# Per-tile ordering of the accumulating scatters in the expert stage, with the buffer-reuse waits that go with it

A Trainium2 kernel in raw Bass, reviewed for correctness before it was run.

## The reference

~~~python
import numpy as np
import jax
import jax.numpy as jnp
def _softmax(x, axis=-1):
    return jax.nn.softmax(x, axis=axis)
def _gelu(x):
    return jax.nn.gelu(x, approximate=True)
def _silu(x):
    return jax.nn.silu(x)
def _sigmoid(x):
    return jax.nn.sigmoid(x)
def _layernorm(x, axis=-1, eps=1e-05):
    m = jnp.mean(x, axis=axis, keepdims=True)
    v = jnp.var(x, axis=axis, keepdims=True)
    return (x - m) / jnp.sqrt(v + eps)
def _scatter_add(tgt, idx, src, axis=0):
    return tgt.at[idx].add(src)
def _segment_sum(src, seg, n):
    return jax.ops.segment_sum(src, seg, n)
kernel_name = 'mk_sandwich_d1_jaxref_r4_a9de32'
def setup_inputs(seed: int=0):
    np.random.seed(seed)
    _w = jnp.asarray
    def _L0_attn_setup():
        import jax, jax.numpy as jnp
        import numpy as np
        B, S, D, H = (2, 512, 512, 16)
        HD = D // H
        SCALE = 1.0 / np.sqrt(D).astype(np.float32)
        key = jax.random.key(seed)
        k1, k2, k3 = jax.random.split(key, 3)
        x = jax.random.normal(k1, (B, S, D), dtype=jnp.float32)
        W_qkv = jax.random.normal(k2, (3 * D, D), dtype=jnp.float32) * (1.0 / np.sqrt(D))
        W_proj = jax.random.normal(k3, (D, D), dtype=jnp.float32) * (1.0 / np.sqrt(D))
        return {'x': x, 'W_qkv': W_qkv, 'W_proj': W_proj}
    _L0_attn_in = _L0_attn_setup()
    def _L0_ffn_setup():
        import jax, jax.numpy as jnp
        import numpy as np
        B, S, D = (2, 512, 512)
        MOE_D = 352
        E = 16
        K = 6
        ALPHA = 0.001
        def _moe_forward(x, gate_w, w_gate, w_up, w_down):
            b, s, d = x.shape
            T = b * s
            h = x.reshape(T, d)
            logits = h @ gate_w.T
            scores = jax.nn.softmax(logits.astype(jnp.float32), axis=-1)
            topk_w, topk_idx = jax.lax.top_k(scores, K)
            cw = jnp.zeros((T, E), jnp.float32)
            cw = cw.at[jnp.arange(T)[:, None], topk_idx].add(topk_w)
            y = jnp.zeros((T, d), x.dtype)
            for e in range(E):
                g = h @ w_gate[e].T
                u = h @ w_up[e].T
                out = jax.nn.silu(g) * u @ w_down[e].T
                y = y + cw[:, e:e + 1].astype(x.dtype) * out
            counts = jnp.sum(jax.nn.one_hot(topk_idx.reshape(b, s * K), E, dtype=jnp.float32), axis=1)
            ce = counts * (E / (s * K))
            scores_bse = scores.reshape(b, s, E)
            aux = jnp.mean(jnp.sum(ce * scores_bse.mean(axis=1), axis=1)) * ALPHA
            return (y.reshape(b, s, d), aux)
        key = jax.random.key(seed)
        ks = jax.random.split(key, 5)
        sd = 1.0 / np.sqrt(D)
        sm = 1.0 / np.sqrt(MOE_D)
        return {'x': jax.random.normal(ks[0], (B, S, D), jnp.float32), 'gate_w': jax.random.normal(ks[1], (E, D), jnp.float32) * sd, 'w_gate': jax.random.normal(ks[2], (E, MOE_D, D), jnp.float32) * sd, 'w_up': jax.random.normal(ks[3], (E, MOE_D, D), jnp.float32) * sd, 'w_down': jax.random.normal(ks[4], (E, D, MOE_D), jnp.float32) * sm}
    _L0_ffn_in = _L0_ffn_setup()
    _d = {'L0_attn_x': _L0_attn_in['x'], 'L0_attn_W_qkv': _L0_attn_in['W_qkv'], 'L0_attn_W_proj': _L0_attn_in['W_proj'], 'L0_ffn_gate_w': _L0_ffn_in['gate_w'], 'L0_ffn_w_gate': _L0_ffn_in['w_gate'], 'L0_ffn_w_up': _L0_ffn_in['w_up'], 'L0_ffn_w_down': _L0_ffn_in['w_down']}
    _x0 = _d['L0_attn_x']
    _d['L0_attn_x'] = jax.random.normal(jax.random.fold_in(jax.random.key(seed), 1), (1, 2048, 512), dtype=_x0.dtype)
    del _x0
    return _d
def reference(L0_attn_x, L0_attn_W_qkv, L0_attn_W_proj, L0_ffn_gate_w, L0_ffn_w_gate, L0_ffn_w_up, L0_ffn_w_down):
    def _L0_attn_ref(x, W_qkv, W_proj):
        import jax, jax.numpy as jnp
        import numpy as np
        B, S, D, H = (2, 512, 512, 16)
        HD = D // H
        SCALE = 1.0 / np.sqrt(D).astype(np.float32)
        b, s, d = x.shape
        qkv = x @ W_qkv.T
        q, k, v = jnp.split(qkv, 3, axis=-1)
        q = q.reshape(b, s, H, HD).transpose(0, 2, 1, 3)
        k = k.reshape(b, s, H, HD).transpose(0, 2, 1, 3)
        v = v.reshape(b, s, H, HD).transpose(0, 2, 1, 3)
        attn = jnp.einsum('bhqd,bhkd->bhqk', q, k) * SCALE
        causal = jnp.tril(jnp.ones((s, s), dtype=bool))
        attn = jnp.where(causal[None, None], attn, -jnp.inf)
        probs = jax.nn.softmax(attn, axis=-1)
        out = jnp.einsum('bhqk,bhkd->bhqd', probs, v)
        out = out.transpose(0, 2, 1, 3).reshape(b, s, d)
        return out @ W_proj.T
    def _L0_ffn_ref(x, gate_w, w_gate, w_up, w_down):
        import jax, jax.numpy as jnp
        import numpy as np
        B, S, D = (2, 512, 512)
        MOE_D = 352
        E = 16
        K = 6
        ALPHA = 0.001
        def _moe_forward(x, gate_w, w_gate, w_up, w_down):
            b, s, d = x.shape
            T = b * s
            h = x.reshape(T, d)
            logits = h @ gate_w.T
            scores = jax.nn.softmax(logits.astype(jnp.float32), axis=-1)
            topk_w, topk_idx = jax.lax.top_k(scores, K)
            cw = jnp.zeros((T, E), jnp.float32)
            cw = cw.at[jnp.arange(T)[:, None], topk_idx].add(topk_w)
            y = jnp.zeros((T, d), x.dtype)
            for e in range(E):
                g = h @ w_gate[e].T
                u = h @ w_up[e].T
                out = jax.nn.silu(g) * u @ w_down[e].T
                y = y + cw[:, e:e + 1].astype(x.dtype) * out
            counts = jnp.sum(jax.nn.one_hot(topk_idx.reshape(b, s * K), E, dtype=jnp.float32), axis=1)
            ce = counts * (E / (s * K))
            scores_bse = scores.reshape(b, s, E)
            aux = jnp.mean(jnp.sum(ce * scores_bse.mean(axis=1), axis=1)) * ALPHA
            return (y.reshape(b, s, d), aux)
        y, _aux = _moe_forward(x, gate_w, w_gate, w_up, w_down)
        return y
    x = L0_attn_x
    x = x + _layernorm(_L0_attn_ref(_layernorm(x, axis=-1), L0_attn_W_qkv, L0_attn_W_proj), axis=-1)
    x = x + _layernorm(_L0_ffn_ref(_layernorm(x, axis=-1), L0_ffn_gate_w, L0_ffn_w_gate, L0_ffn_w_up, L0_ffn_w_down), axis=-1)
    return x
_drawn_inputs = setup_inputs
def setup_inputs(seed=0):
    import zlib
    import numpy as np
    out = dict(_drawn_inputs(seed))
    spreads = {}
    factors = {}
    for name, (base, spread) in spreads.items():
        noise = np.random.default_rng([zlib.crc32(name.encode()), seed]).standard_normal(out[name].shape)
        drawn = base * np.exp(spread * noise) if base else spread * noise
        out[name] = jnp.asarray(drawn.astype(out[name].dtype))
    for name, factor in factors.items():
        out[name] = (out[name] * factor).astype(out[name].dtype)
    return out
~~~

## The kernel before

This version failed with a data race:

~~~text
RaceCondition: Single-core race (core 0)
READ(acc_rows) without proper synchronization with prior op WRITE(acc_rows) that updates m_y_added to 48, but this READ only waited on m_y_added >= 32. Both are SDMA packets (numbered per (queue, engine) ring, over the whole run, in the order their producers registered them): prior is packet #12 on SWDGE queue 0 (qPoolDynamic) engine 11; current is packet #13 on SWDGE queue 0 (qPoolDynamic) engine 11: same ring (engine 11), but no packet from #12 up to (not including) #13 carries DMB, and a bit on the later packet itself orders nothing before it. Remedy: DMB on the earlier packet (or one betwe [cut]
Prior Instruction I-9375 :  PL DMACopy out=[dt.float32@acc_rows_set:[[512, 2176], [1, 512]]] in=[dt.float32@m_y_out_set+1024:[[2048, 128], [1, 512]], dt.int32@m_row_ids_set+2:[[8, 128], [1, 1]], R[Pool_last_index_9373]] queue=qPoolDynamic mode=Copy oob_is_err=True cce_op=AluOpType.add single_packet=False ant_dge_precooked=False  update:S[m_y_added]+=16
Current Instruction I-9378 :  PL DMACopy out=[dt.float32@acc_rows_set:[[512, 2176], [1, 512]]] in=[dt.float32@m_y_out_set+1536:[[2048, 128], [1, 512]], dt.int32@m_row_ids_set+3:[[8, 128], [1, 1]], R[Pool_last_index_9376]] queue=qPoolDynamic mode=Copy oob_is_err=True cce_op=AluOpType.add single_packet=False ant_dge_precooked=False  update:S[m_y_added]+=16
~~~

Parts that the change does not touch are left out, as marked.

~~~python
from contextlib import ExitStack
import numpy as np
import concourse.bass as bass
from concourse import mybir
F32 = mybir.dt.float32
F32R = mybir.dt.float32r
ALU = mybir.AluOpType
ACT = mybir.ActivationFunctionType
AX_X = mybir.AxisListType.X
P = 128
T, D, H = 2048, 512, 16
HD = D // H
E, F, TOPK = 16, 352, 6
KC = D // P
NT = T // P
NB = 512
NTB = T // NB
EPS = 1e-5
SCALE = float(1.0 / np.sqrt(D))
MASKED = -1e30
LOWEST = -3e38
VW = 2 * HD + 1
PIECE = 256
VPIECES = D // PIECE
QK_PIECES = 2 * D // PIECE
PIECE_UNITS = PIECE // P * NTB
CHUNKS = E * F // P
PAIRS = CHUNKS // 2
SPLITS = 6
GROUP = 32
NGROUPS = E * F // GROUP
GPE = F // GROUP
# ... lines 33 to 41 left out
def inside(t, offset, total):
    return not isinstance(t, int) or 0 <= t + offset < total
def f32(ap):
    return ap.bitcast(F32)
def one(ap, t):
    return ap[bass.ds(t, 1)].rearrange("a p d -> (a p) d")
def three_passes(nc, out, pairs, chunks, part=None):
    for c in part or range(chunks):
        a_hi, a_lo, b_hi, b_lo = pairs(c)
# ... lines 51 to 68 left out
def stage_embed_qkv(nc, x_dram, wqkv_dram, rows, v_all, ident, ln_consts, qk_dram, multi, head0_landed, parked, masks):
    with ExitStack() as ctx:
        sb = lambda n, s, d: ctx.enter_context(nc.sbuf_tensor(n, s, d))
        pb = lambda n, s: ctx.enter_context(nc.psum_tensor(n, s, F32))
        sem = lambda n: ctx.enter_context(nc.semaphore(n))
# ... lines 74 to 102 left out
        def slot_of(q):
            return (VPIECES + q) % 3
        def qk_units(eng, unit, before=lambda n: None):
            for q in range(QK_PIECES):
                for f in range(PIECE // P):
# ... lines 108 to 117 left out
        def _(sp):
# ... lines 119 to 123 left out
            def tile(t, k):
# ... lines 125 to 127 left out
                sp.wait_ge(xt_lo_done, t + 1)
                toks = bass.ds(t * P, P)
                sp.dma_start(f32(xT_hi[:, :, toks]), f32(xt_hi[:, k % 2])).then_inc(xT_copied[k % 2], 16)
                sp.dma_start(f32(xT_lo[:, :, toks]), f32(xt_lo[:, k % 2])).then_inc(xT_copied[k % 2], 16)
# ... lines 132 to 134 left out
            def park(n, k, q, f, tb):
                which, row = 1 - q // 2, (q % 2) * PIECE + f * P
                sp.wait_ge(unit_lo_done, n + 1)
                for part, src in enumerate((qk_hi, qk_lo)):
                    sp.dma_start(qk_dram[2 * which + part, row:row + P, bass.ds(tb * NB, NB)],
                                 f32(src[:, k, :])).then_inc(parked[k], 16)
            def first_head(n):
# ... lines 142 to 150 left out
        def _(pool):
# ... lines 152 to 159 left out
            def inverse_deviation(t, k):
                pool.wait_ge(aggr, t + 1)
                if inside(t, -1, NT):
                    pool.wait_ge(rstd_done, t)
                nc.gpsimd.tensor_tensor(veps[:], mv[:, k % 2, 1:2], ln_consts[:, 0:1], ALU.add).then_inc(veps_done, 1)
                pool.wait_ge(veps_done, t + 1)
                nc.gpsimd.tensor_tensor(rstd[:, k % 2], veps[:], ln_consts[:, 1:2], ALU.pow).then_inc(rstd_done, 1)
# ... lines 167 to 190 left out
        def _(act):
# ... lines 192 to 196 left out
            def high_parts(t, k):
# ... lines 198 to 203 left out
                if inside(t, -1, NT):
                    act.wait_ge(v_ready, t)
                    nc.scalar.activation(v_all[:, :, bass.ds(t - 1, 1), 0:HD].rearrange("p h a c -> p (h a) c"),
                                         vp[:, (k - 1) % 2, :].rearrange("p (h c) -> p h c", h=H),
                                         ACT.Copy).then_inc(v_hi_done, 1)
# ... lines 209 to 216 left out
        def _(dve):
# ... lines 218 to 229 left out
            def low_parts(t, k):
# ... lines 231 to 241 left out
                if inside(t, -1, NT):
                    dve.wait_ge(v_hi_done, t)
                    v_tile = v_all[:, :, bass.ds(t - 1, 1), :].rearrange("p h a c -> p (h a) c")
                    nc.vector.tensor_tensor(v_tile[:, :, HD:2 * HD],
                                            vp[:, (k - 1) % 2, :].rearrange("p (h c) -> p h c", h=H),
# ... lines 247 to 263 left out
        def _(pe):
# ... lines 265 to 286 left out
            def unit(n, k, q, f, tb):
# ... lines 288 to 291 left out
                if not isinstance(n, int) or n >= 2:
                    pe.wait_ge(unit_lo_done, n - 1)
                cols, toks = slice(f * P, (f + 1) * P), bass.ds(tb * NB, NB)
                three_passes(nc, qp[:, k, :],
                             lambda c: (w_hi[:, slot_of(q), c, cols], w_lo[:, slot_of(q), c, cols],
                                        xT_hi[:, c, toks], xT_lo[:, c, toks]), KC).then_inc(unit_ready, 1)
            qk_units(pe, unit)
S_TILES = [(j, kp, 2 * P * max(0, kp - 2 * j)) for j in range(NTB) for kp in range(2 * j + 2)]
NS = len(S_TILES)
J_FIRST = [next(t for t, s in enumerate(S_TILES) if s[0] == j) for j in range(NTB)]
J_LAST = [max(t for t, s in enumerate(S_TILES) if s[0] == j) for j in range(NTB)]
LAG = 4
RING = 5
PIECES = [(qb, kb) for qb in range(NT) for kb in range(qb // 4 + 1)]
NPC = len(PIECES)
QA = 12
NPC_A = sum(1 for qb, _ in PIECES if qb < QA)
PIECES_AT = (0, 0, 0, 0, 2, 3, 3, 3, 4, 1, 1, 2, 1, 3, 3, 3, 3, 3, 3, 2)
PIECES_AT_A = next(t for t in range(NS) if sum(PIECES_AT[:t]) >= NPC_A)
assert sum(PIECES_AT) == NPC and NS == len(PIECES_AT) and NS % RING == 0
SHARED_AT = {3: "max_b", 6: 3, 9: 0, 15: 1, 16: "max_a", 18: 2}
KQ_LOADS = 6
FW = VW + 1
HI_DVE, HI_DVE_LAST = {2, 3, 9, 17, 18}, {1, 2, 3, 4, 5, 7, 8, 9, 11, 13, 15, 17, 19}
LO_POOL, LO_POOL_LAST = set(range(NS)) - {0, 1, 7, 10, 17, 18}, {0, 4, 8, 10, 11, 12, 16, 18}
FIRST_AT = (0, 1, 2)
# ... lines 318 to 331 left out
def stage_attention(nc, rows, v_all, ident, qk_dram, multi, head0_landed, parked, masks, flat, wproj_dram, wgate_dram,
                    wproj_landed):
    with ExitStack() as ctx:
        sb = lambda n, s, d: ctx.enter_context(nc.sbuf_tensor(n, s, d))
        pb = lambda n, s: ctx.enter_context(nc.psum_tensor(n, s, F32))
        sem = lambda n: ctx.enter_context(nc.semaphore(n))
        K_ROWS, ROW_MAX = 3 * HD, 3 * HD
# ... lines 339 to 391 left out
        def _(sp):
            def load_head(h, p):
                for dst, parts in ((ks[p], (2, 3, 2)), (qs[p], (0, 0, 1))):
                    for n, part in enumerate(parts):
                        sp.dma_start(f32(dst[n * HD:(n + 1) * HD, :]),
                                     qk_dram[part, bass.ds(h * HD, HD), :]).then_inc(kq_landed[p], 16)
            def load_v(h, p):
                sp.dma_start(f32(vs[p][:]), f32(v_all[:, bass.ds(h, 1), :, :]).rearrange("p a t c -> p (a t) c")
                             ).then_inc(v_landed[p], 16)
            def send_max_a(p):
# ... lines 402 to 429 left out
        def _(pool):
            for p in range(2):
                nc.gpsimd.memset(f32(ks[p][ROW_MAX:ROW_MAX + 1, :]), 1.0).then_inc(ones_set, 1)
            def store_out(h, g, j):
                pool.wait_ge(out_read, g + 1)
                nc.gpsimd.tensor_tensor(o_sum[:], o_turned[:, :, 0:HD], o_turned[:, :, HD:2 * HD], ALU.add
                                        ).then_inc(out_summed, 1)
                pool.wait_ge(out_summed, g + 1)
                pool.wait_ge(recip_done, g + 1)
                nc.gpsimd.tensor_tensor(rows[:, NTB * j:NTB * (j + 1), bass.ds(h * HD, HD)], o_sum[:],
                                        recip[:].to_broadcast([P, NTB, HD]), ALU.mult
                                        ).then_inc(out_stored, 1)
# ... lines 442 to 484 left out
        def _(dve):
# ... lines 486 to 497 left out
            def maxima_out(h, part):
                dst, done = (max_rows, max_a_out) if part == "a" else (max_rows_b, max_b_out)
                dve.wait_ge(max_turned, h * 2 + (1 if part == "a" else 2))
                nc.vector.tensor_scalar(dst[:, :], shared[0:dst.shape[0], 0:P], -1.0, None, ALU.mult).then_inc(done, 1)
            def read_out(g):
                dve.wait_ge(out_turned, g + 1)
# ... lines 504 to 677 left out
ROUTED_EARLY = 2
I32 = mybir.dt.int32
F16 = mybir.dt.float16
ROWS_B = 2 * P
BLOCKS = (T * TOPK + E * (ROWS_B - 1)) // ROWS_B
TILES = 2 * BLOCKS
GU = KC * 2 * F
WCOLS = GU + 3 * D
HROW = D + E
SLOTS = T // P
NO_SLOT = E * SLOTS
HCH = ((0, 128), (128, 128), (256, 96))
W_PARTS = tuple((c * 2 * F, (c + 1) * 2 * F) for c in range(KC)) + tuple((GU + c * D, GU + (c + 1) * D) for c in range(3))
GU_PARTS = KC
DVE_PARTS, POOL_PARTS = (0, 2, 4), (1, 3, 5, 6)
DVE_GU, POOL_GU = 2, 2
BATCHES = ((0, 4), (4, 8), (8, 12), (12, 15), (15, 16))
ROUTE_AT = tuple(hi + 2 for _, hi in BATCHES)
ONEHOT_AT = {}
# ... lines 697 to 699 left out
STEPS = ONEHOT_AT[NT - 1] + 2
SPLIT_FROM = 9
def stage_project(nc, x_dram, w_landed, w_proj, w_gate, wexp_dram, rows, ident, ln_consts, h_dram, acc_dram, w_raw0,
                  w_hi0, w_lo0, ids, expert_of, column_of, chosen):
    with ExitStack() as ctx:
        sb = lambda n, s, d: ctx.enter_context(nc.sbuf_tensor(n, s, d))
        pb = lambda n, s: ctx.enter_context(nc.psum_tensor(n, s, F32))
        sem = lambda n: ctx.enter_context(nc.semaphore(n))
# ... lines 708 to 784 left out
        CONSTANTS = 15
        block = ctx.enter_context(nc.Block())
        @block.sync
        def _(sp):
# ... lines 789 to 791 left out
            sp.wait_ge(zeros_set, 1)
            sp.dma_start(acc_dram.rearrange("(n p) d -> p n d", p=P),
                         zeros[:, 0:D].unsqueeze(1).to_broadcast([P, NT + 1, D])).then_inc(cleared, 16)
            sp.dma_start(h_dram[T:T + P, :], zeros[:]).then_inc(cleared, 16)
# ... lines 796 to 813 left out
        def _(pool):
# ... lines 815 to 839 left out
            def inverse_deviation(t, which, j, aggr, done):
                pool.wait_ge(aggr, t + 1)
                if t:
                    pool.wait_ge(done, t)
                nc.gpsimd.tensor_tensor(veps[:, which], mv[:, which, j, 1:2], ln_consts[:, 0:1], ALU.add).then_inc(veps_done[which], 1)
                pool.wait_ge(veps_done[which], t + 1)
                nc.gpsimd.tensor_tensor(rstd[:, which, j], veps[:, which], ln_consts[:, 1:2], ALU.pow).then_inc(done, 1)
            for t in range(STEPS):
# ... lines 848 to 851 left out
                if t < NT:
                    pool.wait_ge(branch_ready, t + 1)
                    pool.wait_ge(x_landed[t % 4], 16 * (t // 4 + 1))
                    nc.gpsimd.tensor_tensor(rows[:, t, :], branch[:, t % 2, :], x_in[:, t % 4, :],
                                            ALU.add).then_inc(x1_ready, 1)
                if SPLIT_FROM <= t < SPLIT_FROM + len(W_PARTS):
                    i = t - SPLIT_FROM
# ... lines 859 to 907 left out
        def _(dve):
# ... lines 909 to 920 left out
            def route_batch(b):
# ... lines 922 to 949 left out
                dve.wait_ge(route, routed[0])
                nc.vector.tensor_scalar(mask[:, tiles], rest[:, tiles, 0:E], 0.0, None, ALU.is_lt).then_inc(mask_ready, 1)
                dve.wait_ge(mask_ready, b + 1)
                nc.vector.tensor_tensor(cw[:, tiles], scores[:, tiles, 0:E], mask[:, tiles], ALU.mult).then_inc(cw_ready, 1)
                then_route(nc.vector.reduce_sum(in_batch[:], mask[:, tiles].rearrange("p t e -> p e t"), AX_X))
                dve.wait_ge(route, routed[0])
                if b:
                    dve.wait_ge(earlier_ready, b)
                nc.vector.tensor_tensor(earlier[:, b + 1, :], earlier[:, b, :], in_batch[:], ALU.add).then_inc(earlier_ready, 1)
            def place_batch(b):
                lo, hi = BATCHES[b]
                n, tiles = hi - lo, slice(lo, hi)
                dve.wait_ge(rank_ready, b + 1)
                nc.vector.scalar_tensor_tensor(place[:, tiles], mask[:, tiles], float(-2 * T),
                                               rank_ps[:, 0:n * E].rearrange("p (t e) -> p t e", t=n),
                                               ALU.mult, ALU.add).then_inc(place_ready, 1)
                dve.wait_ge(place_ready, b + 1)
                then_route(nc.vector.tensor_scalar(group_of[:, tiles], place[:, tiles], 7, None, ALU.arith_shift_right))
                then_route(nc.vector.tensor_scalar(lane_of[:, tiles], place[:, tiles], P - 1, None, ALU.bitwise_and))
                dve.wait_ge(route, routed[0])
                if b == 0:
# ... lines 971 to 1039 left out
            then_table(nc.vector.reduce_sum(blocks[:], over[:], AX_X))
            then_table(nc.vector.tensor_scalar(blocks[:, 0:1], blocks[:, 0:1], 1.0, None, ALU.max))
            then_table(nc.vector.tensor_tensor_scan(ends[:, 1:E + 1], ones_row[:], blocks[:], 0.0, ALU.mult, ALU.add))
            dve.wait_ge(listed, NT)
            found = list_ps[:, 0:NO_SLOT]
            then_table(nc.vector.tensor_scalar(empty[:], found, 0.0, spare_id[:, 0:1], ALU.is_equal, ALU.mult))
            then_table(nc.vector.scalar_tensor_tensor(ids[:, 0:NO_SLOT], found, -1.0, empty[:], ALU.add, ALU.add))
            then_table(nc.vector.tensor_tensor(past[:], ends[:].unsqueeze(1).to_broadcast([P, BLOCKS, E + 1]),
                                               block_iota[:].unsqueeze(2).to_broadcast([P, BLOCKS, E + 1]), ALU.is_gt))
            then_table(nc.vector.reduce_sum(left[:], past[:, :, 1:E + 1], AX_X))
            then_table(nc.vector.tensor_scalar(left[:], left[:], 1.0, -1.0, ALU.max, ALU.mult))
            then_table(nc.vector.tensor_scalar(expert_of[:], left[:], float(E), None, ALU.add))
            then_table(nc.vector.tensor_tensor(chosen[:], past[:, :, 1:E + 1], past[:, :, 0:E], ALU.subtract))
            then_table(nc.vector.scalar_tensor_tensor(first_col[:], ends[:, 0:E], -2.0, expert_cols[:], ALU.mult, ALU.add))
            then_table(nc.vector.tensor_tensor(col_part[:], chosen[:], first_col[:].unsqueeze(1).to_broadcast([P, BLOCKS, E]),
                                               ALU.mult))
            then_table(nc.vector.reduce_sum(col_sum[:], col_part[:], AX_X))
            then_table(nc.vector.tensor_tensor(col_step[:].unsqueeze(2), block_cols[:].unsqueeze(2), past[:, :, E:E + 1],
                                               ALU.mult))
            then_table(nc.vector.scalar_tensor_tensor(column_of[:], col_sum[:], float(NO_SLOT), col_step[:], ALU.add, ALU.add))
        @block.tensor
        def _(pe):
# ... lines 1062 to 1137 left out
def stage_experts(nc, w_dram, h_dram, acc_dram, out_dram, rows, ident, ln_consts, w_raw0, w_hi0, w_lo0, ids, expert_of,
                  column_of, chosen, gathered):
    with ExitStack() as ctx:
        sb = lambda n, s, d: ctx.enter_context(nc.sbuf_tensor(n, s, d))
        pb = lambda n, s: ctx.enter_context(nc.psum_tensor(n, s, F32))
        sem = lambda n: ctx.enter_context(nc.semaphore(n))
# ... lines 1144 to 1151 left out
        at_lo = sb("m_at_lo", [P, 2, 3, P], F32R)
        y_out = sb("m_y_out", [P, 4, D], F32)
        picked = sb("m_picked", [P, 4, E], F32)
        share = sb("m_share", [P, 4, 1], F32)
        row_ids = sb("m_row_ids", [P, 4, 2], I32)
        st = sb("m_st", [P, 4, 6], F32)
        mv = sb("m_mv", [P, 4, 2], F32)
# ... lines 1159 to 1169 left out
        picked_done, share_done = sem("m_picked_done"), sem("m_share_done")
        g_ready, u_ready, gate_done, act_done = sem("m_g_ready"), sem("m_u_ready"), sem("m_gate_done"), sem("m_act_done")
        at_ready, at_hi_done, at_lo_done = sem("m_at_ready"), sem("m_at_hi_done"), sem("m_at_lo_done")
        y_ready, y_done, y_added = sem("m_y_ready"), sem("m_y_done"), sem("m_y_added")
        acc_landed = [sem(f"m_acc_landed{i}") for i in range(4)]
        stats, aggr, veps_done, rstd_done = sem("m_stats"), sem("m_aggr"), sem("m_veps_done"), sem("m_rstd_done")
        ln_ready, out_ready, out_stored = sem("m_ln_ready"), sem("m_out_ready"), sem("m_out_stored")
        block = ctx.enter_context(nc.Block())
        NDVE, NPOOL, NHI = len(DVE_PARTS), len(POOL_PARTS), len(W_PARTS)
        def blocks(step):
            for b in range(BLOCKS):
                step(b, b)
        def from_block(b, least):
            return not isinstance(b, int) or b >= least
        def landed(b, k):
            return (b - k % 2) * 8 + 16 * (k % 2)
        def final_tile(t):
            return w_raw[t // 8][:, (t % 8) * D:(t % 8 + 1) * D]
        @block.sync
        def _(sp):
            def load(b, k):
                e = sp.value_load(expert_of[0:1, bass.ds(b, 1)], min_val=0, max_val=E - 1)
                sp.dma_start(w_raw[k % 2][:], w_dram[bass.ds(e, 1)].rearrange("a p n -> (a p) n")
                             ).then_inc(w_landed[k % 2], 16)
            load(1, 1)
            load(2, 2)
            def step(b, k):
                if from_block(b, 1) and inside(b, 2, BLOCKS):
                    sp.wait_ge(w_lo_dve, b * NDVE)
                    sp.wait_ge(w_lo_pool, b * NPOOL)
                    load(b + 2, k + 2)
            blocks(step)
            sp.wait_ge(y_added, 32 * BLOCKS)
            sp.wait_ge(w_lo_dve, (BLOCKS - 1) * NDVE)
            sp.wait_ge(w_lo_pool, (BLOCKS - 1) * NPOOL)
            sp.wait_ge(y_ready, TILES)
            for t in range(NT):
                sp.dma_start(final_tile(t), acc_dram[t * P:(t + 1) * P, :]).then_inc(acc_landed[t % 4], 16)
            for t in range(NT):
                sp.wait_ge(out_ready, t + 1)
                sp.dma_start(out_dram[t], rows[:, t, :]).then_inc(out_stored, 16)
            sp.wait_ge(out_stored, 16 * NT)
        @block.gpsimd
        def _(pool):
            def gather(b, k):
                if from_block(b, 2):
                    pool.wait_ge(ht_ready, b * 2 - 2)
                    pool.wait_ge(share_done, b * 2 - 2)
                if from_block(b, 4):
                    pool.wait_ge(y_added, b * 32 - 96)
                col = pool.value_load(column_of[0:1, bass.ds(b, 1)], min_val=0, max_val=NO_SLOT)
                nc.gpsimd.tensor_copy(row_ids[:, k % 4, :], ids[:, bass.ds(col, 2)]).then_inc(ids_ready, 1)
                pool.wait_ge(ids_ready, b + 1)
                for h in range(2):
                    nc.gpsimd.indirect_dma_start(
                        gathered[:, k % 2 * 2 + h, :], None, h_dram,
                        bass.IndirectOffsetOnAxis(ap=row_ids[:, k % 4, h:h + 1], axis=0)).then_inc(h_landed[k % 2], 16)
            def scatter(b, k):
                pool.wait_ge(y_done, b * 2 + 2)
                if from_block(b, 1):
                    pool.wait_ge(y_added, b * 32)
                for h in range(2):
                    nc.gpsimd.indirect_dma_start(
                        acc_dram, bass.IndirectOffsetOnAxis(ap=row_ids[:, k % 4, h:h + 1], axis=0),
                        y_out[:, k % 2 * 2 + h, :], None, compute_op=ALU.add).then_inc(y_added, 16)
            def low(b, k, n):
                a, z = W_PARTS[POOL_PARTS[n]]
                pool.wait_ge(w_hi_done, b * NHI + (POOL_PARTS[n] + 1 - NHI))
                nc.gpsimd.tensor_tensor(w_lo[k % 2][:, a:z], w_raw[k % 2][:, a:z], f32(w_hi[k % 2][:, a:z]),
                                        ALU.subtract).then_inc(w_lo_pool, 1)
            gather(0, 0)
            gather(1, 1)
            def step(b, k):
                if inside(b, 1, BLOCKS):
                    for n in range(POOL_GU):
                        low(b + 1, k + 1, n)
                if inside(b, 2, BLOCKS):
                    gather(b + 2, k + 2)
                if from_block(b, 1):
                    scatter(b - 1, k - 1)
                if inside(b, 1, BLOCKS):
                    for n in range(POOL_GU, NPOOL):
                        low(b + 1, k + 1, n)
            blocks(step)
            scatter(BLOCKS - 1, BLOCKS - 1)
            for q in range(NT // 4):
                pool.wait_ge(aggr, 4 * q + 4)
                nc.gpsimd.tensor_scalar(veps[:], mv[:, :, 1:2], EPS, None, ALU.add).then_inc(veps_done, 1)
                pool.wait_ge(veps_done, q + 1)
                nc.gpsimd.tensor_tensor(rstd[:], veps[:], ln_consts[:, 1:2].to_broadcast([P, 4]).unsqueeze(2),
                                        ALU.pow).then_inc(rstd_done, 1)
                for t in range(4 * q, 4 * q + 4):
                    pool.wait_ge(ln_ready, t + 1)
                    nc.gpsimd.tensor_tensor(rows[:, t, :], rows[:, t, :], final_tile(t), ALU.add).then_inc(out_ready, 1)
        @block.scalar
        def _(act):
            def high_part(t, k):
                act.wait_ge(ht_ready, t + 1)
                if from_block(t, 2):
                    act.wait_ge(u_ready, t - 1)
                nc.scalar.activation(ht_hi[:, k % 2].rearrange("p c q -> p (c q)"), ht_ps[:], ACT.Copy).then_inc(ht_hi_done, 1)
            def silu(t, k):
                act.wait_ge(g_ready, t + 1)
                if from_block(t, 2):
                    act.wait_ge(act_done, t - 1)
                nc.scalar.activation(gate[:, k % 2, :], gp[:, 0:F], ACT.Silu).then_inc(gate_done, 1)
            def hidden_high(t, k):
                act.wait_ge(at_ready, t + 1)
                if from_block(t, 2):
                    act.wait_ge(y_ready, t - 1)
                nc.scalar.activation(at_hi[:, k % 2, 0:2].rearrange("p c q -> p (c q)"), at_ps[:, 0:2 * P],
                                     ACT.Copy).then_inc(at_hi_done, 1)
                nc.scalar.activation(at_hi[0:96, k % 2, 2], at_ps[0:96, 2 * P:3 * P], ACT.Copy).then_inc(at_hi_done, 1)
            def split(b, k, i):
                a, z = W_PARTS[i]
                if i == 0:
                    act.wait_ge(w_landed[k % 2], landed(b, k))
                    if from_block(b, 2):
                        act.wait_ge(u_ready, b * 2 - 2)
                if i == GU_PARTS and from_block(b, 2):
                    act.wait_ge(y_ready, b * 2 - 2)
                nc.scalar.activation(w_hi[k % 2][:, a:z], w_raw[k % 2][:, a:z], ACT.Copy).then_inc(w_hi_done, 1)
            high_part(0, 0)
            def step(b, k):
                for h in range(2):
                    t, j = b * 2 + h, k * 2 + h
                    silu(t, j)
                    if from_block(b, 1) or h:
                        hidden_high(t - 1, j - 1)
                    if h == 0 or inside(b, 1, BLOCKS):
                        high_part(t + 1, j + 1)
                    if inside(b, 1, BLOCKS):
                        for i in range(GU_PARTS) if h == 0 else range(GU_PARTS, NHI):
                            split(b + 1, k + 1, i)
            blocks(step)
            hidden_high(TILES - 1, TILES - 1)
        @block.vector
        def _(dve):
            def low_part(t, k, b, kb):
                dve.wait_ge(h_landed[kb % 2], (b - kb % 2) * 16 + 32)
                if from_block(t, 4):
                    dve.wait_ge(y_done, t - 3)
                nc.vector.tensor_tensor(picked[:, k % 4, :], gathered[:, k % 4, D:HROW], chosen[:, bass.ds(b, 1), :]
                                        .rearrange("p a e -> p (a e)"), ALU.mult).then_inc(picked_done, 1)
                dve.wait_ge(ht_hi_done, t + 1)
                if from_block(t, 2):
                    dve.wait_ge(u_ready, t - 1)
                nc.vector.tensor_tensor(ht_lo[:, k % 2].rearrange("p c q -> p (c q)"), ht_ps[:],
                                        f32(ht_hi[:, k % 2]).rearrange("p c q -> p (c q)"),
                                        ALU.subtract).then_inc(ht_lo_done, 1)
                dve.wait_ge(picked_done, t + 1)
                nc.vector.reduce_sum(share[:, k % 4, :], picked[:, k % 4, :], AX_X).then_inc(share_done, 1)
            def hidden_low(t, k):
                dve.wait_ge(at_hi_done, t * 2 + 2)
                if from_block(t, 2):
                    dve.wait_ge(y_ready, t - 1)
                nc.vector.tensor_tensor(at_lo[:, k % 2, 0:2].rearrange("p c q -> p (c q)"), at_ps[:, 0:2 * P],
                                        f32(at_hi[:, k % 2, 0:2]).rearrange("p c q -> p (c q)"),
                                        ALU.subtract).then_inc(at_lo_done, 1)
                nc.vector.tensor_tensor(at_lo[0:96, k % 2, 2], at_ps[0:96, 2 * P:3 * P], f32(at_hi[0:96, k % 2, 2]),
                                        ALU.subtract).then_inc(at_lo_done, 1)
            def times_gate(t, k):
                dve.wait_ge(gate_done, t + 1)
                dve.wait_ge(u_ready, t + 1)
                if from_block(t, 2):
                    dve.wait_ge(at_ready, t - 1)
                nc.vector.tensor_tensor(act_f[:, k % 2, :], up[:, 0:F], gate[:, k % 2, :], ALU.mult).then_inc(act_done, 1)
            def weigh(t, k, b):
                dve.wait_ge(y_ready, t + 1)
                dve.wait_ge(share_done, t + 1)
                if from_block(t, 4):
                    dve.wait_ge(y_added, b * 32 - 32)
                nc.vector.tensor_scalar(y_out[:, k % 4, :], yp[:, k % 2, :], share[:, k % 4, 0:1], None,
                                        ALU.mult).then_inc(y_done, 1)
            def low(b, k, n):
                a, z = W_PARTS[DVE_PARTS[n]]
                dve.wait_ge(w_hi_done, b * NHI + (DVE_PARTS[n] + 1 - NHI))
                nc.vector.tensor_tensor(w_lo[k % 2][:, a:z], w_raw[k % 2][:, a:z], f32(w_hi[k % 2][:, a:z]),
                                        ALU.subtract).then_inc(w_lo_dve, 1)
            low_part(0, 0, 0, 0)
            def step(b, k):
                more = inside(b, 1, BLOCKS)
                for h in range(2):
                    t, j = b * 2 + h, k * 2 + h
                    if from_block(b, 1) or h:
                        hidden_low(t - 1, j - 1)
                    if h == 0:
                        low_part(t + 1, j + 1, b, k)
                    elif more:
                        low_part(t + 1, j + 1, b + 1, k + 1)
                    if more:
                        low(b + 1, k + 1, 0 if h == 0 else 2)
                    times_gate(t, j)
                    if more and h == 0:
                        low(b + 1, k + 1, 1)
                    if h:
                        weigh(t - 1, j - 1, b)
                    elif from_block(b, 1):
                        weigh(t - 1, j - 1, b - 1)
            blocks(step)
            hidden_low(TILES - 1, TILES - 1)
            weigh(TILES - 1, TILES - 1, BLOCKS - 1)
            for q in range(NT // 4):
                for t in range(4 * q, 4 * q + 4):
                    dve.wait_ge(acc_landed[t % 4], 16 * (q + 1))
                    nc.vector.bn_stats(st[:, t % 4], final_tile(t)).then_inc(stats, 1)
                for t in range(4 * q, 4 * q + 4):
                    dve.wait_ge(stats, t + 1)
                    if q:
                        dve.wait_ge(rstd_done, q)
                    nc.vector.bn_aggr(mv[:, t % 4], st[:, t % 4]).then_inc(aggr, 1)
                dve.wait_ge(rstd_done, q + 1)
                for t in range(4 * q, 4 * q + 4):
                    nc.vector.tensor_scalar(final_tile(t), final_tile(t), mv[:, t % 4, 0:1], rstd[:, t % 4, 0:1],
                                            ALU.subtract, ALU.mult).then_inc(ln_ready, 1)
        @block.tensor
        def _(pe):
            def turn_rows(t, k, b, kb):
                pe.wait_ge(h_landed[kb % 2], (b - kb % 2) * 16 + 32)
                if from_block(t, 1):
                    pe.wait_ge(ht_lo_done, t)
                for c in range(KC):
                    last = nc.tensor.transpose(ht_ps[:, c * P:(c + 1) * P], gathered[:, k % 4, c * P:(c + 1) * P], ident[:])
                last.then_inc(ht_ready, 1)
            def hidden(t, k, w, m, bank, ready):
                for c in range(KC):
                    cols = slice(c * 2 * F + m * F, c * 2 * F + (m + 1) * F)
                    last = three_passes(nc, bank[:, 0:F], lambda c: (ht_hi[:, k % 2, c], ht_lo[:, k % 2, c],
                                                                     w_hi[w][:, cols], w_lo[w][:, cols]), KC, (c,))
                last.then_inc(ready, 1)
            def turn_hidden(t, k):
                pe.wait_ge(act_done, t + 1)
                if from_block(t, 1):
                    pe.wait_ge(at_lo_done, t * 2)
                for c, (f0, n) in enumerate(HCH):
                    last = nc.tensor.transpose(at_ps[0:n, c * P:(c + 1) * P], act_f[:, k % 2, f0:f0 + n], ident[:])
                last.then_inc(at_ready, 1)
            def down(t, k, w):
                pe.wait_ge(at_lo_done, t * 2 + 2)
                if from_block(t, 2):
                    pe.wait_ge(y_done, t - 1)
                def pairs(c):
                    n, cols = HCH[c][1], slice(GU + c * D, GU + (c + 1) * D)
# ... lines 1413 to 1415 left out
            def step(b, k):
                for h in range(2):
                    t, j = b * 2 + h, k * 2 + h
                    pe.wait_ge(ht_lo_done, t + 1)
                    if from_block(t, 1):
                        pe.wait_ge(gate_done, t)
                    if h == 0 and from_block(b, 1):
                        pe.wait_ge(w_lo_dve, b * NDVE + (DVE_GU - NDVE))
                        pe.wait_ge(w_lo_pool, b * NPOOL + (POOL_GU - NPOOL))
                    hidden(t, j, k % 2, 0, gp, g_ready)
                    if from_block(t, 1) or h:
                        turn_hidden(t - 1, j - 1)
                    if h == 0:
# ... lines 1429 to 1432 left out
                    if h:
                        if from_block(b, 1):
                            pe.wait_ge(w_lo_dve, b * NDVE)
                            pe.wait_ge(w_lo_pool, b * NPOOL)
                        down(t - 1, j - 1, k % 2)
                    elif from_block(b, 1):
                        down(t - 1, j - 1, (k - 1) % 2)
            blocks(step)
            turn_hidden(TILES - 1, TILES - 1)
            down(TILES - 1, TILES - 1, (BLOCKS - 1) % 2)
def build_layer(nc, x, wqkv, wproj, wgate, wexp, out):
    qk_dram = nc.dram_tensor("qk_parts", [4, D, T], F32, kind="Internal").ap()
    h_dram = nc.dram_tensor("h_rows", [T + P, HROW], F32, kind="Internal").ap()
    acc_dram = nc.dram_tensor("acc_rows", [T + P, D], F32, kind="Internal").ap()
    x_tiles = x.rearrange("(n p) d -> n p d", p=P)
    out_tiles = out.rearrange("(n p) d -> n p d", p=P)
    with ExitStack() as ctx:
        rows = ctx.enter_context(nc.sbuf_tensor("rows", [P, NT, D], F32))
        ident = ctx.enter_context(nc.sbuf_tensor("ident", [P, P], F32))
        ln_consts = ctx.enter_context(nc.sbuf_tensor("ln_consts", [P, 2], F32))
        with nc.sbuf_tensor("multi", [P, 2, T], F32R) as multi:
            pass
        flat = ctx.enter_context(nc.sbuf_tensor("multi_raw", [P, 2 * T], F32))
        head0_landed = ctx.enter_context(nc.semaphore("head0_landed"))
        wproj_landed = ctx.enter_context(nc.semaphore("wproj_landed"))
        with ExitStack() as early:
            v_all = early.enter_context(nc.sbuf_tensor("v_all", [P, H, NT, VW], F32R))
            masks = {n: early.enter_context(nc.sbuf_tensor(n, shape, dtype)) for n, shape, dtype in (
# ... lines 1461 to 1464 left out
            parked = [early.enter_context(nc.semaphore(f"qk_parked{i}")) for i in range(2)]
# ... lines 1466 to 1469 left out
        w_raw0 = ctx.enter_context(nc.sbuf_tensor("m_w_raw0", [P, WCOLS], F32))
        w_hi0 = ctx.enter_context(nc.sbuf_tensor("m_w_hi0", [P, WCOLS], F32R))
        w_lo0 = ctx.enter_context(nc.sbuf_tensor("m_w_lo0", [P, WCOLS], F32R))
        ids = ctx.enter_context(nc.sbuf_tensor("list_ids", [P, NO_SLOT + 2], I32))
        expert_of = ctx.enter_context(nc.sbuf_tensor("expert_of", [P, BLOCKS], I32))
        column_of = ctx.enter_context(nc.sbuf_tensor("column_of", [P, BLOCKS], I32))
        chosen = ctx.enter_context(nc.sbuf_tensor("chosen", [P, BLOCKS, E], F32))
        w_proj = flat[:, 0:KC * D].rearrange("p (k n) -> p k n", k=KC)
        w_gate = flat[:, KC * D:KC * (D + E)].rearrange("p (k n) -> p k n", k=KC)
        gathered = ctx.enter_context(nc.sbuf_tensor("gathered", [P, 4, HROW], F32))
        stage_project(nc, x_tiles, wproj_landed, w_proj, w_gate, wexp, rows, ident, ln_consts, h_dram, acc_dram,
                      w_raw0, w_hi0, w_lo0, ids, expert_of, column_of, chosen)
        stage_experts(nc, wexp, h_dram, acc_dram, out_tiles, rows, ident, ln_consts, w_raw0, w_hi0, w_lo0, ids,
                      expert_of, column_of, chosen, gathered)
def kernel(L0_attn_x, L0_attn_W_qkv, L0_attn_W_proj, L0_ffn_gate_w, L0_ffn_w_gate, L0_ffn_w_up, L0_ffn_w_down):
# ... lines 1485 to 1488 left out
    wexp = np.zeros((E, P, WCOLS), np.float32)
    halves = np.concatenate([np.asarray(L0_ffn_w_gate), np.asarray(L0_ffn_w_up)], axis=1)
    wexp[:, :, 0:GU] = halves.transpose(0, 2, 1).reshape(E, KC, P, 2 * F).transpose(0, 2, 1, 3).reshape(E, P, GU)
    down = np.asarray(L0_ffn_w_down).transpose(0, 2, 1)
# ... lines 1493 to 1502 left out
    aps = {n: nc.dram_tensor(n, a.shape, mybir.dt.from_np(a.dtype), kind="ExternalInput").ap() for n, a in arrays.items()}
    out = nc.dram_tensor("out", (T, D), F32, kind="ExternalOutput").ap()
# ... lines 1505 to 1508 left out
~~~

## The change

The expert stage adds each 128-row tile of weighted expert outputs into the DRAM accumulator with an indirect accumulate DMA. The change issues these scatters one tile at a time, each after the previous one has fully landed, so that two tiles naming the same row cannot overlap. The first tile of a finished block is sent at the top of the next step and the second after the next gather, which lets Pool work cover the latency between them. The wait that frees a `y_out` slot is restated per tile to match.

~~~diff
--- before.py
+++ after.py
@@ -1223,36 +1223,38 @@
                 for h in range(2):
                     nc.gpsimd.indirect_dma_start(
                         gathered[:, k % 2 * 2 + h, :], None, h_dram,
                         bass.IndirectOffsetOnAxis(ap=row_ids[:, k % 4, h:h + 1], axis=0)).then_inc(h_landed[k % 2], 16)
-            def scatter(b, k):
-                pool.wait_ge(y_done, b * 2 + 2)
-                if from_block(b, 1):
-                    pool.wait_ge(y_added, b * 32)
-                for h in range(2):
-                    nc.gpsimd.indirect_dma_start(
-                        acc_dram, bass.IndirectOffsetOnAxis(ap=row_ids[:, k % 4, h:h + 1], axis=0),
-                        y_out[:, k % 2 * 2 + h, :], None, compute_op=ALU.add).then_inc(y_added, 16)
+            def scatter(t):
+                pool.wait_ge(y_done, t + 1)
+                if t:
+                    pool.wait_ge(y_added, 16 * t)
+                nc.gpsimd.indirect_dma_start(
+                    acc_dram, bass.IndirectOffsetOnAxis(ap=row_ids[:, t // 2 % 4, t % 2:t % 2 + 1], axis=0),
+                    y_out[:, t % 4, :], None, compute_op=ALU.add).then_inc(y_added, 16)
             def low(b, k, n):
                 a, z = W_PARTS[POOL_PARTS[n]]
                 pool.wait_ge(w_hi_done, b * NHI + (POOL_PARTS[n] + 1 - NHI))
                 nc.gpsimd.tensor_tensor(w_lo[k % 2][:, a:z], w_raw[k % 2][:, a:z], f32(w_hi[k % 2][:, a:z]),
                                         ALU.subtract).then_inc(w_lo_pool, 1)
             gather(0, 0)
             gather(1, 1)
             def step(b, k):
+                if b:
+                    scatter(2 * b - 2)
                 if inside(b, 1, BLOCKS):
                     for n in range(POOL_GU):
                         low(b + 1, k + 1, n)
                 if inside(b, 2, BLOCKS):
                     gather(b + 2, k + 2)
-                if from_block(b, 1):
-                    scatter(b - 1, k - 1)
+                if b:
+                    scatter(2 * b - 1)
                 if inside(b, 1, BLOCKS):
                     for n in range(POOL_GU, NPOOL):
                         low(b + 1, k + 1, n)
             blocks(step)
-            scatter(BLOCKS - 1, BLOCKS - 1)
+            scatter(TILES - 2)
+            scatter(TILES - 1)
             for q in range(NT // 4):
                 pool.wait_ge(aggr, 4 * q + 4)
                 nc.gpsimd.tensor_scalar(veps[:], mv[:, :, 1:2], EPS, None, ALU.add).then_inc(veps_done, 1)
                 pool.wait_ge(veps_done, q + 1)
@@ -1337,9 +1339,9 @@
             def weigh(t, k, b):
                 dve.wait_ge(y_ready, t + 1)
                 dve.wait_ge(share_done, t + 1)
                 if from_block(t, 4):
-                    dve.wait_ge(y_added, b * 32 - 32)
+                    dve.wait_ge(y_added, t * 16 - 48)
                 nc.vector.tensor_scalar(y_out[:, k % 4, :], yp[:, k % 2, :], share[:, k % 4, 0:1], None,
                                         ALU.mult).then_inc(y_done, 1)
             def low(b, k, n):
                 a, z = W_PARTS[DVE_PARTS[n]]
~~~

## The check

The check is the build for the chip, then a run in the instruction-level simulator with its race detector on. The run must end, and the outputs must be finite and agree with the reference within bounds. The ways it can end:

A. it passes
B. a data race: two accesses to the same memory (SBUF, PSUM or DRAM) that nothing orders, a PSUM bank conflict among them
C. a semaphore race: a wait that different increments can meet, or an increment or clear that is not ordered with a wait and can change what the wait sees
D. deadlock or hang: instructions wait on each other for ever, whether the build finds the cycle, the simulator stops, or the run times out
E. NaN or inf turns up in an output or on the way
F. wrong values: finite, but they differ from the reference by more than the check allows
G. a read of memory that was never written or still holds another tile's data, or an access out of bounds
H. the build refuses the kernel: no space, an operand or instruction that the hardware rules do not allow, or a check of the builder such as low-precision accumulation
I. the chip stops the program with an error

## The review, before the run

**Scatter against scatter on `acc_rows`.** The reported pair was the two halves of block 1, which shared one wait. Padding lanes use spare rows, so two partly empty tiles can name the same row. Now `scatter(t)` runs `pool.wait_ge(y_added, 16 * t)` before issue. Only scatters increment `y_added`, and scatter t is issued only after 16t, so 16t means exactly that tiles 0..t-1 have landed. The Trainium skill's "DMA: Bandwidth & Descriptors" asks for this full completion wait between accumulates on the same bytes. Closed.

**Coverage.** Step b sends tiles 2b-2 and 2b-1 for b = 1..62, which is 0..123. The tail sends 124 and 125. With BLOCKS = 63 and TILES = 126 the total is 2016 = `32 * BLOCKS`, which SP awaits before reading the accumulator. Closed.

**Indices.** `t // 2 % 4` is the block slot that `gather` wrote, `t % 2` is the half, and `t % 4` equals the old `k % 2 * 2 + h`. Closed.

**`y_out` reuse.** `weigh(t)` overwrites the slot of tile t-4. It waits for `t * 16 - 48` = 16(t-3), so scatters 0..t-4 are complete. At t = 4 the wait is 16, which is scatter 0. Because scatters are serial, no later one can fill that count. Closed.

**`row_ids` reuse.** `gather(b)` overwrites block b-4 and waits for `b * 32 - 96` = 16(2(b-4)+2), which is both tiles of that block. Its gather readers are covered through `ht_ready`, since PE waited on `h_landed`. Closed.

**Deadlock from the earlier scatter.** At step b, Pool first needs `y_done` ≥ 2b-1. That is `weigh(2b-2)`, the last DVE item of step b-1.
- `down(2b-2)` on PE needs `w_lo_pool` ≥ (b-1)·4, finished at Pool step b-2.
- `turn_rows(2b)` needs gather(b), issued at Pool step b-2.
- `split(b, …)` on ACT needs load(b), gated on `w_lo_pool` ≥ (b-2)·4.
- `weigh(2b-2)` needs `y_added` ≥ 16(2b-5), long issued.

None needs `low(b+1)` or `gather(b+2)`, which now follow the scatter. The second scatter needs `weigh(2b-1)` in DVE step b, h = 0. That path depends on `low(b, …)` and loads from earlier Pool steps. No cycle.

**Weights.** `low(b+1)` still waits on `w_hi_done`. ACT raises that only after `u_ready` or `y_ready` shows the old slot consumed. Moving the scatter ahead changes none of these edges.

**Tail, not reached by the failing run.**
- Final tiles need 8·512 = 4096 of the 4352 columns of `w_raw`. SP waits on both `w_lo` counters first.
- `st` and `veps` reuse is ordered through `aggr` and `rstd_done`.
- `rstd` reuse is ordered because Pool waits `ln_ready`.
- `mv` is rewritten by `bn_aggr` after the DVE normalisation read it. A wait on the later `stats` increment, on an in-order engine, stands between.

**Least trusted place.** SP issues all 16 accumulator loads with no wait between them, `.then_inc(acc_landed[t % 4], 16)`. Tiles t, t+4, t+8 and t+12 share a semaphore while in flight. DVE waits for intermediate values, `16 * (q + 1)`. On hardware, engine completions of tile 4 could help satisfy the wait for tile 0. The reported message labels the prior DMA with the value it brings the semaphore to; tile t brings its semaphore to 16(t//4+1), exactly what DVE awaits. By that accounting the reads are ordered. A stricter check of shared increments would object. This code is unchanged, and the earlier run stopped before it.

**Numerics.** Padding rows gather zeros and land outside the output. The arithmetic is unchanged, and serial accumulation removes lost additions. A flipped top-k choice is a small residual risk.

Chances: A 0.63, B 0.11, C 0.12, D 0.03, E 0.01, F 0.06, G 0.02, H 0.01, I 0.01.

Forecast: A

## The result

The version failed with a semaphore race.

~~~text
SemaphoreRace: DVE (I-16664) waits for semaphore $236 m_acc_landed0 >= 16, which can be met by SP (I-9181) (incremented it to 16) and also by SP (I-9185) (incremented it to 32): on hardware the wait may pass after either.
~~~

## The repair

A later version passed the same check. Against the failing version:

~~~diff
--- before.py
+++ after.py
@@ -1197,20 +1197,22 @@
                 if from_block(b, 1) and inside(b, 2, BLOCKS):
                     sp.wait_ge(w_lo_dve, b * NDVE)
                     sp.wait_ge(w_lo_pool, b * NPOOL)
                     load(b + 2, k + 2)
             blocks(step)
             sp.wait_ge(y_added, 32 * BLOCKS)
             sp.wait_ge(w_lo_dve, (BLOCKS - 1) * NDVE)
             sp.wait_ge(w_lo_pool, (BLOCKS - 1) * NPOOL)
             sp.wait_ge(y_ready, TILES)
-            for t in range(NT):
-                sp.dma_start(final_tile(t), acc_dram[t * P:(t + 1) * P, :]).then_inc(acc_landed[t % 4], 16)
+            for q in range(NT // 4):
+                sp.dma_start(w_raw[q // 2][:, q % 2 * 4 * D:(q % 2 + 1) * 4 * D].rearrange("p (n d) -> p n d", n=4),
+                             acc_dram[q * 4 * P:(q + 1) * 4 * P, :].rearrange("(n p) d -> p n d", p=P)
+                             ).then_inc(acc_landed[q], 16)
             for t in range(NT):
                 sp.wait_ge(out_ready, t + 1)
                 sp.dma_start(out_dram[t], rows[:, t, :]).then_inc(out_stored, 16)
             sp.wait_ge(out_stored, 16 * NT)
         @block.gpsimd
         def _(pool):
             def gather(b, k):
                 if from_block(b, 2):
                     pool.wait_ge(ht_ready, b * 2 - 2)
@@ -1367,19 +1369,19 @@
                     if h:
                         weigh(t - 1, j - 1, b)
                     elif from_block(b, 1):
                         weigh(t - 1, j - 1, b - 1)
             blocks(step)
             hidden_low(TILES - 1, TILES - 1)
             weigh(TILES - 1, TILES - 1, BLOCKS - 1)
             for q in range(NT // 4):
                 for t in range(4 * q, 4 * q + 4):
-                    dve.wait_ge(acc_landed[t % 4], 16 * (q + 1))
+                    dve.wait_ge(acc_landed[q], 16)
                     nc.vector.bn_stats(st[:, t % 4], final_tile(t)).then_inc(stats, 1)
                 for t in range(4 * q, 4 * q + 4):
                     dve.wait_ge(stats, t + 1)
                     if q:
                         dve.wait_ge(rstd_done, q)
                     nc.vector.bn_aggr(mv[:, t % 4], st[:, t % 4]).then_inc(aggr, 1)
                 dve.wait_ge(rstd_done, q + 1)
                 for t in range(4 * q, 4 * q + 4):
                     nc.vector.tensor_scalar(final_tile(t), final_tile(t), mv[:, t % 4, 0:1], rstd[:, t % 4, 0:1],
~~~

## Which parts matter

Each of these was run through the same check:

- only the part of the repair at lines 1206 to 1207 (from `for t in range(NT):`) of the failing version: deadlocked ("DeadlockException: Deadlock detected! / simulate(): machine quiescent with 21 timeline(s) still parked — deadlock: /   core 0 I-11862: parked on SemWait { wait: SyncWait { sync_type: semaphore, id: 241, ant_name: Some("m_aggr"), wait_mode: sem_ge_imm, wait_value: Some(8), wait_reg: None }, receive_overhead_ns: 35 }")
- only the part of the repair at lines 1376 to 1376 (from `dve.wait_ge(acc_landed[t % 4], 16 * (q + 1))`) of the failing version: failed with a semaphore race, as before

## Why

The fault is in the tail of the expert stage, where the accumulator is read back. SP runs this loop without a wait between its trips:

`for t in range(NT):`
`sp.dma_start(final_tile(t), acc_dram[t * P:(t + 1) * P, :]).then_inc(acc_landed[t % 4], 16)`

There are 16 tiles and four semaphores. `acc_landed[0]` is raised by tiles 0, 4, 8 and 12, taking its nominal total through 16, 32, 48 and 64. All four DMAs can be in flight at once.

DVE waits with `dve.wait_ge(acc_landed[t % 4], 16 * (q + 1))`. On that semaphore the value 16 is awaited only at q = 0, t = 0, so I-16664 is the wait for tile 0. The increment to 16 (I-9181) is tile 0's load and the increment to 32 (I-9185) is tile 4's. Nothing holds tile 4's load back until tile 0's has landed or DVE has passed its wait. A count of 16 therefore does not say which load landed. The tool reports exactly this: the wait "can be met by" either.

The waits for 32 and 48 are ambiguous in the same way. Only 64, the full sum, would name every load on that semaphore. The message shows only the first wait.

The repair changes two places:

- SP issues one DMA per group of four tiles, `.then_inc(acc_landed[q], 16)`. NT // 4 is 4, so each semaphore gets exactly one increment in this stage.
- DVE waits `dve.wait_ge(acc_landed[q], 16)`, the full count of the one DMA that carries the group.

The addresses stay the same. `final_tile(4q + i)` lies in `w_raw[q // 2]` at column `(q % 2 * 4 + i) * D`, which is the new slice. The source view `"(n p) d -> p n d"` puts accumulator tile 4q + n at position n. This is a cure, because no other increment exists that could meet the wait.

The runs of the parts show that both places are needed together.

With only the SP part, each `acc_landed` semaphore stops at 16. In code order, DVE at q = 1 first waits for `acc_landed[0]` to reach 32, and only afterwards reaches the `bn_stats` and `bn_aggr` of that group. Pool at q = 1 waits `pool.wait_ge(aggr, 4 * q + 4)`, which is 8. DVE waits for a count that no remaining instruction supplies, and Pool waits for DVE. That matches the printed park on `m_aggr` at 8. The message's other parked timelines are not shown.

With only the DVE part, the 16 loads still share four semaphores, and the run failed with a semaphore race as before. That run's message text is not shown.

The scatter and `weigh` edits under review are not the cause of this failure. The repair leaves them as they are, and the passing version contains them. The faulty lines already stood in the earlier version, whose printed failure was the race between scatters.

Merging four tiles into one DMA is one way to give each load its own semaphore. Sixteen semaphores, one per tile, with a wait for 16 on each, would name each load as well, if the kernel has that many left (not run).

## On a chip

It could do harm on a chip. The skill page "DMA: Bandwidth & Descriptors" says that up to 16 DMA engines each add their own part of the count, and that two in-flight DMAs sharing a semaphore can let a wait pass early, seen on trn2 as stale partitions. Here `bn_stats` could then read old expert weights still in `w_raw` in place of accumulator rows; no chip run of this kernel is shown.

## The review in hindsight

The review named the cause and the mechanism but chose A, giving C 0.12. It quoted `.then_inc(acc_landed[t % 4], 16)` and wrote that "engine completions of tile 4 could help satisfy the wait for tile 0."

The step that went wrong came next: "By that accounting the reads are ordered." It took the label of a data-race message, where the prior DMA is listed with the value it brings the semaphore to, as evidence that a shared counter is judged in issue order. That message concerned an access that waited too low. It did not show how a wait that two increments can meet is treated.

The review already held the right test. It closed `y_added` because "scatter t is issued only after 16t". Applied to the SP loop, that test fails at once, since tile 4's load is issued with no wait on tile 0's.

It also wrote "This code is unchanged, and the earlier run stopped before it." That meant the tail had no passing run shown behind it, which was a reason for more suspicion.

Its account of the scatters, the `y_out` waits and the absence of a deadlock agrees with the later pass.

## What to carry to other kernels

For every semaphore raised by several DMAs, check either that each wait asks for the total of all increments that can have been issued before it passes, those already landed included, or that a later DMA is issued only after the earlier one is known to have landed. While the transfers can be in flight together, an intermediate value such as 16 of 64 does not name one of them. When an earlier run stopped at a fault, treat unchanged code past that point as untested. When the grouping of increments changes, change the waits with it, since one half alone deadlocked here and the other half left the race.
